# A change to a kernel

A Trainium2 kernel in raw Bass. Each change is traced through the code before it is run; then its result is given, and at the end why.

## The inputs

The reference program's inputs, by name, type and shape:

~~~text
x: float32 [16, 128, 128]
cond_64: float32 [16, 64]
mask_BxS_bf1: bool [16, 128]
L0_cond_wt: float32 [8, 128]
L0_cond_wg: float32 [8, 64]
L0_cond_w_gate: float32 [8, 128, 64]
L0_cond_w_up: float32 [8, 128, 64]
L0_cond_w_down: float32 [8, 64, 128]
L0_cond_sw_gate: float32 [128, 128]
L0_cond_sw_up: float32 [128, 128]
L0_cond_sw_down: float32 [128, 128]
L1_cond_g_norm: float32 [128]
L1_cond_Wq: float32 [128, 1024]
L1_cond_Wkv: float32 [128, 128]
L1_cond_q_scale: float32 [64]
L1_cond_k_scale: float32 [64]
L1_cond_null_attn_bias: float32 [16]
L1_cond_w0: float32 [1, 128]
L1_cond_b0: float32 [128]
L1_cond_g0: float32 [128]
L1_cond_w1: float32 [128, 128]
L1_cond_b1: float32 [128]
L1_cond_g1: float32 [128]
L1_cond_w2: float32 [128, 16]
L1_cond_b2: float32 [16]
L1_cond_Wout: float32 [1024, 128]
L1_cond_g_out: float32 [128]
~~~

## The kernel

This version passes the check below. Parts that the changes do not touch are left out, as marked.

~~~python
from contextlib import ExitStack
import numpy as np
import concourse.bass as bass
from concourse import mybir
F32 = mybir.dt.float32
BF16 = mybir.dt.bfloat16
F16 = mybir.dt.float16
U8 = mybir.dt.uint8
ALU = mybir.AluOpType
ACT = mybir.ActivationFunctionType
AX = mybir.AxisListType
B, T, H = 16, 128, 128
E, M = 8, 64
NH, D = 16, 64
EC = E * M // 128
MC = EC + 1
GB = 4
NG = B // GB
GT = GB * T
HG = 4
HGS = NH // HG
PAIRS = NH // 2
LN_EPS = 1e-5
NEG = -1e30
NORM_MIN = 1e-12
NORM_SCALE = 256.0
SLOPE = 0.01
REL = 2 * T - 1
C_IDENT, C_RANK, C_POS = 0, 128, 128 + B * E
C_FLIP, C_NSEL = C_POS + 1, C_POS + 129
CONST = C_NSEL + PAIRS * NH
C_FIRST, C_LAST = slice(0, C_FLIP), slice(C_FLIP, CONST)
ROWS = 6 * H + 2 * NH + 3 * D
def head_view(ap, g):
    v = ap.rearrange("p (G i r) -> p G r i", G=NH // 8, r=2)
    return v[:, g // 2, g % 2, :]
def build(nc, a, out):
    ctx = ExitStack()
    with ctx:
        def sb(name, shape, dt=F32):
            return ctx.enter_context(nc.sbuf_tensor(name, shape, dt))
        def psum(name, shape, dt=F32):
            return ctx.enter_context(nc.psum_tensor(name, shape, dt))
        def sem(name):
            return ctx.enter_context(nc.semaphore(name))
# ... lines 46 to 64 left out
        b2, nullb = (rows[:, 6 * H + k * NH:6 * H + (k + 1) * NH] for k in range(2))
        nkrow, qrow, krow = (rows[:, 6 * H + 2 * NH + k * D:6 * H + 2 * NH + (k + 1) * D] for k in range(3))
        cond = sb("cond", [B, D])
        wtT = sb("wtT", [128, E])
# ... lines 69 to 71 left out
        gnorm = sb("gnorm", [128, 1])
        qsc = sb("qsc", [128, 1])
        ksc = sb("ksc", [128, 1])
        ksc8 = sb("ksc8", [128, 1])
        nvcol = sb("nvcol", [128, 1])
        nvblk = sb("nvblk", [128, PAIRS, NH])
        nvw = sb("nvw", [NH, H])
        frs = sb("frs", [128, D])
        nulls = sb("nulls", [128, 8])
        w1 = sb("w1", [128, H])
        w2 = sb("w2", [128, NH])
# ... lines 83 to 111 left out
        fro = sb("fro", [128, 8])
# ... lines 113 to 117 left out
        nmr = sb("nmr", [128, 1])
        k2 = sb("k2", [128, D])
        qT = sb("qT", [128, PAIRS, T])
        kT = sb("kT", [128, T])
# ... lines 122 to 143 left out
        scratch = nc.dram_tensor("relbias_scratch", (NH, REL), F32, kind="Internal").ap()
        l_pos, l_route, l_moe, l_att, l_mask = (sem(n) for n in (
            "l_pos", "l_route", "l_moe", "l_att", "l_mask"))
        l_rows, l_late = sem("l_rows"), sem("l_late")
        l_x = [sem(f"l_x{g}") for g in range(NG)]
        d_rel, d_bias, d_out = sem("d_rel"), sem("d_bias"), sem("d_out")
        one = {n: sem(n) for n in (
            "p_wt", "p_gl", "p_xT", "p_lg", "p_cT", "p_h1T", "p_h1", "p_h2T", "p_rel", "p_relT", "p_nvw", "p_bias", "p_xnT",
            "a_e1", "a_e2", "a_r1", "a_exp", "a_ln", "a_var", "a_nk", "a_bias", "a_xT", "a_cT", "a_xnT", "a_hT", "a_relT", "a_wo", "g_nvblk", "g_nk", "v_fror", "v_nkrow",
            "v_wt", "v_gl", "v_gld", "v_xT", "v_d", "v_cp", "v_cT", "v_hs", "v_hg", "v_hT", "v_relT", "v_var", "v_xn",
            "v_xnT", "v_nk", "v_nv", "v_nvw", "v_wkvn", "v_lnp", "v_ones", "v_fro", "v_wo", "p_fro", "a_fro", "g_mask")}
        v_set, a_set = sem("v_set"), sem("a_set")
        m_gate, m_up, m_cb, m_d, m_lk, m_hu, m_h, m_x1, m_st, m_sq, m_vr, m_sd, m_nt, m_xn = (sem(n) for n in (
# ... lines 157 to 169 left out
        def settle(engine):
            engine.sem_inc(settled, 1)
        def live(m):
            return not isinstance(m, int) or 0 <= m < B
        def later(m):
            return not isinstance(m, int) or m > 0
        def projected(m):
            return bk[0] if isinstance(m, int) and m == B - 1 else bk[5]
        @block.sync
        def _(sp):
            def load(dst, src, s):
                sp.dma_start(dst, src).then_inc(s, 16)
# ... lines 182 to 184 left out
            for g in range(NG):
                load(xa[:, g * GB:(g + 1) * GB, :], a["x"][g * GB:(g + 1) * GB].rearrange("b t h -> t b h"), l_x[g])
                if g == 1:
                    early = slice(0, 3 * H)
                    load(rows[:, early], a["p_rows"][:, early].to_broadcast([128, 3 * H]), l_rows)
            load(w1[:], a["L1_cond_w1"], l_pos)
            late = slice(3 * H, ROWS)
            load(rows[:, late], a["p_rows"][:, late].to_broadcast([128, ROWS - 3 * H]), l_pos)
            for dst, ex, sh in ((wg, "L0_cond_w_gate", "L0_cond_sw_gate"), (wu, "L0_cond_w_up", "L0_cond_sw_up")):
                load(dst[:, 0:EC, :].rearrange("p c (e m) -> p (c e) m", m=M), a[ex].rearrange("e h m -> h e m"), l_moe)
# ... lines 195 to 204 left out
            for half in range(2):
                hs = slice(half * D, (half + 1) * D)
                load(qsc[hs], a["L1_cond_q_scale"].rearrange("(n o) -> n o", o=1), l_att)
                load(ksc[hs], a["L1_cond_k_scale"].rearrange("(n o) -> n o", o=1), l_att)
                load(nvcol[hs], a["cond_64"][1:2, :].rearrange("o n -> n o"), l_att)
            load(masku[:], a["mask"].rearrange("(o b) t -> o b t", o=1).to_broadcast([128, B, T]), l_mask)
# ... lines 211 to 217 left out
            def store(m):
                sp.wait_ge(g_o, 2 * m + 2)
                sp.dma_start(out[bass.ds(m, 1)].rearrange("o t h -> (o t) h"), ores[:]).then_inc(d_out, 16)
# ... lines 221 to 223 left out
        L_ROUTE, L_POS, L_LATE, L_MOE, L_ATT = 16 * 3, 16 * 2, 16 * 2, 16 * 7, 16 * 10
        GATE, UP = (bk[1], bk[2], bk[1], bk[2], bk[0]), (bk[3], bk[4], bk[3], bk[4], bq[:, 1, :])
        CB, Y = bk[5], bq[:, 0, :]
        def filled(q, c):
            return c + 2 if isinstance(q, int) and q == 0 and c in (2, 3) else MC * q + c + 1
        @block.tensor
        def _(pe):
# ... lines 231 to 235 left out
            def logits(g):
                pe.wait_ge(one["a_xT"], g + 1)
                for b in range(g * GB, (g + 1) * GB):
                    last = mm(bk[5][:, b * E:(b + 1) * E], xT[:, b * T:(b + 1) * T], wtT[:], start=False,
                              stop=(b == B - 1), skip_group_check=True)
                if g == NG - 1:
                    last.then_inc(one["p_lg"], 1)
            pe.wait_ge(one["v_wt"], 3)
            mm(bk[0][0:B, 64:64 + E], condT[:], wgT[:], start=True, stop=True).then_inc(one["p_gl"], 1)
            for g in range(NG):
# ... lines 246 to 249 left out
                if g == 0:
                    pe.wait_ge(one["v_gld"], 1)
                    pe.wait_ge(one["v_ones"], 1)
                    mm(bk[5][:, 0:B * E], ones[0:B, :], gl[:].rearrange("p b e -> p (b e)"), start=True, stop=False,
                       skip_group_check=True)
                else:
                    if g == 3:
                        pe.wait_ge(one["v_hT"], 1)
                        pe.wait_ge(l_pos, L_POS)
                        mm(bk[0][:, 0:H], phT[:], w1[:], start=True, stop=True).then_inc(one["p_h1"], 1)
                    logits(g - 1)
                if g == 2:
                    pe.wait_ge(one["v_hs"], 1)
                    tr(bk[0][:, 0:H], ph[:, 0, :], ident).then_inc(one["p_h1T"], 1)
            logits(NG - 1)
            def gate_up(q, c):
                x_q = xT[:, bass.ds(q * GT, GT)]
                first = isinstance(q, int) and q == 0
                if c in (2, 3):
                    read = MC * q + c - 1
                elif not first:
                    read = MC * q if c == EC else MC * q - 2 + c
                if c in (2, 3) or not first:
                    pe.wait_ge(m_lk, read)
                mm(GATE[c][:], wg[:, c, :], x_q, start=True, stop=True).then_inc(m_gate, 1)
                if c in (2, 3) or not first:
                    pe.wait_ge(m_hu, read)
                mm(UP[c][:], wu[:, c, :], x_q, start=True, stop=True).then_inc(m_up, 1)
            def coefficients(q, c):
                if c > 0 or not isinstance(q, int) or q > 0:
                    pe.wait_ge(m_h, EC * q + c)
                settle(pe)
                mm(CB[:], esel[:, c, :], cT[:, bass.ds(q * GT, GT)], start=True, stop=True).then_inc(m_cb, 1)
            def down(q, c):
                if c < EC:
                    pe.wait_ge(m_h, EC * q + c + 1)
                else:
                    pe.wait_ge(m_hu, MC * q + MC)
                if c == 0:
                    if not isinstance(q, int) or q > 0:
                        pe.wait_ge(m_x1, q)
                    mm(Y, zrow[:, 0:128], zrow[:], start=True, stop=False, skip_group_check=True)
                for i in range(GB):
                    last = mm(Y[:, i * H:(i + 1) * H], hh[:, c, i * T:(i + 1) * T], wd[:, c, :],
                              start=False, stop=(c == MC - 1), skip_group_check=True)
                last.then_inc(m_d, 1)
            pe.wait_ge(l_moe, L_MOE)
            gate_up(0, 0)
            pe.wait_ge(l_late, L_LATE)
            pe.wait_ge(one["v_hs"], 2)
            tr(Y[:, 0:H], ph[:, 0, :], ident).then_inc(one["p_h2T"], 1)
            gate_up(0, 1)
            pe.wait_ge(one["a_hT"], 1)
            mm(Y[:, 0:NH], phT[:], w2[:], start=True, stop=True).then_inc(one["p_rel"], 1)
            x_0 = xT[:, 0:GT]
            mm(GATE[EC][:], wg[:, EC, :], x_0, start=True, stop=True).then_inc(m_gate, 1)
            pe.wait_ge(one["v_relT"], 1)
            mm(Y[0:NH, 0:T], rel[:], flip, start=True, stop=True).then_inc(one["p_relT"], 1)
            mm(UP[EC][:], wu[:, EC, :], x_0, start=True, stop=True).then_inc(m_up, 1)
            pe.wait_ge(one["v_cp"], 1)
            pe.wait_ge(one["a_relT"], 1)
            for b in range(B):
                dst = (CB[:], Y)[b // 8].bitcast(BF16)
                last = tr(dst[0:3 * E, (b % 8) * T:(b % 8 + 1) * T], cp[:, b].rearrange("p s e -> p (s e)"), identb[:])
                if b % 8 == 7:
                    last.then_inc(one["p_cT"], 1)
            pe.wait_ge(one["a_cT"], 3)
            coefficients(0, 0)
            pe.wait_ge(one["a_fro"], 1)
            mm(Y[:, 0:1], ones[:], fro[:, 1:2], start=True, stop=True).then_inc(one["p_fro"], 1)
            coefficients(0, 1)
            gate_up(0, 2)
            coefficients(0, 2)
            pe.wait_ge(one["v_fro"], 1)
            down(0, 0)
            gate_up(0, 3)
            coefficients(0, 3)
            down(0, 1)
            down(0, 2)
            with pe.Fori(1, NG) as q:
                for c in range(MC):
                    gate_up(q, c)
                    if c < EC:
                        coefficients(q, c)
                    if c >= 2:
                        down(q, c - 2)
                    else:
                        down(q - 1, c + 3)
            down(NG - 1, 3)
            down(NG - 1, 4)
            SB, PTB, OB, MB, XB = (bk[0], bk[1]), bk[2], bk[3], bk[4], bk[5]
            def scores(m, g):
                if not live(m):
                    return
                if g < 2:
                    pe.wait_ge(c_kT, m + 1)
                else:
                    pe.wait_ge(c_qT, 2 * m + 2)
                if later(m) or g >= 2:
                    pe.wait_ge(e_s, 4 * m + g - 1)
                half = slice(D * (g % 2), D * (g % 2) + D)
                for i in range(HG):
                    last = mm(SB[g % 2][:, i * T:(i + 1) * T], qT[half, HG * (g // 2) + i, :], kT[half, :],
                              start=True, stop=True)
                last.then_inc(t_s, 1)
            def probs_T(m, g):
                if not live(m):
                    return
                pe.wait_ge(c_exp, 4 * m + g + 1)
                if later(m) or g >= 1:
                    pe.wait_ge(e_pl, 4 * m + g)
                for i in range(HG):
                    last = tr(PTB[:, i * T:(i + 1) * T], pr[:, g % 2, i, :], ident)
                last.then_inc(t_pT, 1)
            def values(m, g):
                if not live(m):
                    return
                pe.wait_ge(e_pl, 4 * m + g + 1)
                if g == 0:
                    pe.wait_ge(g_v, 2 * m + 2)
                if later(m) or g >= 1:
                    pe.wait_ge(e_on, 4 * m + g)
                for i in range(HG):
                    o = OB[:, i * (D + 1):(i + 1) * (D + 1)]
                    mm(o, pTh[:, g % 2, i, :], vaug[:, 0, :], start=True, stop=False)
                    mm(o, pTh[:, g % 2, i, :], vaug[:, 1, :], start=False, stop=False)
                    last = mm(o, pTl[:, g % 2, i, :], vaug[:, 0, :], start=False, stop=True)
                last.then_inc(t_av, 1)
            def queries(m, half):
                if not live(m):
                    return
                if half == 0:
                    pe.wait_ge(g_xn, m + 1)
                mm(bq[:, half, :], xnb[:], wq[:, half * 512:(half + 1) * 512], start=True, stop=True).then_inc(t_q, 1)
            def keys_values(m):
                if not live(m):
                    return
                mm(MB[:, 0:NH + 2 * D], xnb[:], wkvn[:], start=True, stop=True).then_inc(t_kv, 1)
            def queries_T(m, half):
                if not live(m):
                    return
                pe.wait_ge(e_qh, 2 * m + half + 1)
                for c in range(4):
                    cc = 4 * half + c
                    last = tr(bq[:, half, c * T:(c + 1) * T], qh[:, 2 * cc:2 * cc + 2, :].rearrange("p h d -> p (h d)"),
                              ident)
                last.then_inc(t_qT, 1)
            def keys_T(m):
                if not live(m):
                    return
                pe.wait_ge(c_kk, m + 1)
                tr(MB[:, 0:T], kk[:].rearrange("p r d -> p (r d)"), ident).then_inc(t_kT, 1)
            def outputs_T(m, half):
                if not live(m):
                    return
                pe.wait_ge(e_on, 4 * m + 2 * half + 2)
                if half == 1:
                    pe.wait_ge(c_oT, 2 * m + 1)
                elif later(m):
                    pe.wait_ge(c_out, m)
                for c in range(4 * half, 4 * half + 4):
                    last = tr(XB[:, (c % 4) * T:(c % 4 + 1) * T], on[:, 2 * c:2 * c + 2, :].rearrange("p h d -> p (h d)"),
                              ident)
                last.then_inc(t_oT, 1)
            def null_weights_T(m):
                if not live(m):
                    return
                if live(m + 2):
                    pe.wait_ge(c_kv, m + 3)
                else:
                    pe.wait_ge(c_kT, B)
                tr(MB[0:NH, 256:256 + T], an[:], ident).then_inc(t_anT, 1)
            def project(m):
                if not live(m):
                    return
                pe.wait_ge(c_oT, 2 * m + 2)
                pe.wait_ge(c_anT, m + 1)
                for c in range(PAIRS):
                    mm(XB[:, 0:H], oT[:, c, :], wo[:, c, :], start=(c == 0), stop=False)
                mm(XB[:, 0:H], anT[:], nvw[:], start=False, stop=True).then_inc(t_out, 1)
# ... lines 430 to 453 left out
            def normalised_T(g, bank):
                pe.wait_ge(m_xn, g + 2)
                for i in range(GB):
                    last = tr(bank[:, i * T:(i + 1) * T], xc[:, g * GB + i, :], ident)
                last.then_inc(one["p_xnT"], 1)
            def biases(g):
                if g >= 2:
                    pe.wait_ge(one["a_bias"], g - 1)
                mm((bk[0], bk[5])[g % 2][:], flip, biasr[:, g * HG:(g + 1) * HG, :].rearrange("p i t -> p (i t)"),
                   start=True, stop=True).then_inc(one["p_bias"], 1)
# ... lines 464 to 472 left out
            pe.wait_ge(one["v_wkvn"], 1)
            queries(0, 0)
            queries(0, 1)
            keys_values(0)
            biases(2)
            biases(3)
            pe.wait_ge(one["a_xnT"], 1)
            pe.wait_ge(one["g_nvblk"], 1)
            pe.wait_ge(one["a_wo"], 2)
            for c in range(PAIRS):
                last = mm(SB[1][0:NH, 0:H], nvblk[:, c, :], wo[:, c, :], start=(c == 0), stop=(c == PAIRS - 1))
            last.then_inc(one["p_nvw"], 1)
            queries_T(0, 0)
            keys_T(0)
            queries_T(0, 1)
            pe.wait_ge(one["a_bias"], HGS)
            scores(0, 0)
            pe.wait_ge(one["a_xnT"], NG - 1)
            pe.wait_ge(one["v_nvw"], 1)
            normalised_T(NG - 1, XB)
            scores(0, 1)
            scores(0, 2)
            step(0)
            pe.wait_ge(one["a_xnT"], NG)
            step(1)
            with pe.Fori(2, B - 1) as n:
                step(n)
            step(B - 1)
            last_half = PAIRS // 2
            outputs_T(B - 1, 0)
            values(B - 1, 3)
            pe.wait_ge(c_oT, 2 * B - 1)
            for c in range(last_half):
                mm(projected(B - 1)[:, 0:H], oT[:, c, :], wo[:, c, :], start=(c == 0), stop=False)
            outputs_T(B - 1, 1)
            null_weights_T(B - 1)
            pe.wait_ge(c_oT, 2 * B)
            pe.wait_ge(c_anT, B)
            for c in range(last_half, PAIRS):
                mm(projected(B - 1)[:, 0:H], oT[:, c, :], wo[:, c, :], start=False, stop=False)
            mm(projected(B - 1)[:, 0:H], anT[:], nvw[:], start=False, stop=True).then_inc(t_out, 1)
        @block.scalar
        def _(act):
            fn = nc.scalar.activation
            nc.scalar.preload_act_table_set("natural_log_exp_and_others")
            def rsqrt_seed(dst, tmp, src, s, base):
                fn(tmp, src, ACT.Ln).then_inc(s, 1)
                act.wait_ge(s, base + 1)
                fn(dst, tmp, ACT.Exp, scale=-0.5).then_inc(s, 1)
            def x_T(g):
                act.wait_ge(one["p_xT"], g + 1)
                fn(xT[:, g * GT:(g + 1) * GT], bk[1 + g][:], ACT.Copy).then_inc(one["a_xT"], 1)
            def deviation(k):
                act.wait_ge(one["v_lnp"], k)
                rsqrt_seed(pstat[:, 11:12], pstat[:, 10:11], pstat[:, 8:9], one["a_r1"], 2 * k - 2)
            def silu(k):
                act.wait_ge(one["v_hg"], k)
                fn(ph[:, 2, :], ph[:, 1, :], ACT.Exp, scale=-1.0).then_inc(one["a_e1"], 1)
            x_T(0)
            deviation(1)
            x_T(1)
            silu(1)
            x_T(2)
            x_T(3)
            deviation(2)
            silu(2)
            act.wait_ge(one["v_d"], 1)
            fn(rt[:, 1], rt[:, 0], ACT.Exp, scale=0.5).then_inc(one["a_exp"], 1)
            act.wait_ge(one["p_h2T"], 1)
            fn(phT[:], bq[:, 0, 0:H], ACT.Copy).then_inc(one["a_hT"], 1)
            act.wait_ge(l_moe, L_MOE)
            fn(esel[:], eself[:], ACT.Copy).then_inc(one["a_cT"], 1)
            def gate(q, c):
                act.wait_ge(m_gate, filled(q, c))
                if not isinstance(q, int):
                    act.wait_ge(m_hu, MC * q - MC + c + 1)
                fn(gs[:, c, :], GATE[c][:], ACT.Copy, scale=SLOPE).then_inc(m_gs, 1)
            gate(0, 0)
            gate(0, 1)
            act.wait_ge(one["p_relT"], 1)
            fn(relT[:, 0:T], bq[0:NH, 0, 0:T], ACT.Copy).then_inc(one["a_relT"], 1)
            act.wait_ge(l_att, L_ATT)
            fn(frs[:], wkvn[:, NH + D:], ACT.Square, scale=gnorm[:, 0:1], accum_out=fro[:, 1:2]).then_inc(one["a_fro"], 1)
            for half in range(2):
                act.wait_ge(one["p_cT"], half + 1)
                fn(cT[:, half * 1024:(half + 1) * 1024], (bk[5][:], bq[:, 0, :])[half].bitcast(BF16)[0:3 * E, :],
                   ACT.Copy).then_inc(one["a_cT"], 1)
            gate(0, 2)
            gate(0, 3)
            act.wait_ge(one["v_fro"], 1)
            rsqrt_seed(fro[:, 4:5], fro[:, 3:4], fro[:, 2:3], one["a_fro"], 1)
            gate(0, 4)
            act.wait_ge(one["v_nk"], 1)
            rsqrt_seed(nulls[:, 2:3], nulls[:, 1:2], nulls[:, 0:1], one["a_nk"], 0)
            fn(wkvn[:, NH + D:], wkvn[:, NH + D:], ACT.Copy, scale=fro[:, 4:5]).then_inc(one["a_wo"], 1)
            act.wait_ge(one["v_fror"], 1)
            wo_all = wo[:].rearrange("p c n -> p (c n)")
            fn(wo_all, wo_all, ACT.Copy, scale=fro[:, 5:6]).then_inc(one["a_wo"], 1)
            def token_deviation(r):
                act.wait_ge(m_vr, 2 * r + 2)
                rsqrt_seed(rstd[:, 2, :], rstd[:, 1, :], rstd[:, 0, :], m_sd, 2 * r)
            with act.Fori(1, NG) as q:
                for c in range(MC):
                    gate(q, c)
                token_deviation(q - 1)
            PTB, OB, MB, XB = bk[2], bk[3], bk[4], bk[5]
            def exps(m, g):
                if not live(m):
                    return
                act.wait_ge(e_nm, 4 * m + g + 1)
                if later(m) or g >= 2:
                    act.wait_ge(t_pT, 4 * m + g - 1)
                hs = slice(HG * g, HG * g + HG)
                fn(pn[:, hs], pnd[:, hs], ACT.Exp)
                for i in range(HG):
                    last = fn(pr[:, g % 2, i, :], ssb[:, g % 2, i, :], ACT.Exp, bias=nm[:, HG * g + i:HG * g + i + 1])
                last.then_inc(c_exp, 1)
            def probs_T(m, g):
                if not live(m):
                    return
                act.wait_ge(t_pT, 4 * m + g + 1)
                fn(pTh[:, g % 2].rearrange("p i t -> p (i t)"), PTB[:], ACT.Copy).then_inc(c_pT, 1)
            def squared_queries(m, half):
                if not live(m):
                    return
                act.wait_ge(t_q, 2 * m + half + 1)
                fn(q2[:, 8 * half:8 * half + 8].rearrange("p h d -> p (h d)"), bq[:, half, :],
                   ACT.Square).then_inc(c_q2, 1)
            def keys_values(m):
                if not live(m):
                    return
                act.wait_ge(t_kv, m + 1)
                if later(m):
                    act.wait_ge(g_v, 2 * m)
                fn(kvs[:], MB[:, 0:NH + 2 * D], ACT.Copy).then_inc(c_kv, 1)
            def outputs_T(m, half):
                if not live(m):
                    return
                act.wait_ge(t_oT, 2 * m + half + 1)
                fn(oT[:, 4 * half:4 * half + 4, :].rearrange("p c t -> p (c t)"), XB[:], ACT.Copy).then_inc(c_oT, 1)
            def null_weights_T(m):
                if not live(m):
                    return
                act.wait_ge(t_anT, m + 1)
                fn(anT[:], MB[0:NH, 256:256 + T], ACT.Copy).then_inc(c_anT, 1)
            def norm_seeds(m):
                if not live(m):
                    return
                act.wait_ge(e_ss, m + 1)
                rsqrt_seed(nw[:, 0, :], lns[:], ss[:], c_lnq, 2 * m)
            def unit_keys(m):
                if not live(m):
                    return
                act.wait_ge(e_nq, 3 * m + 3)
                fn(kk[:], kvs[:, NH:NH + D].rearrange("p (o d) -> p o d", o=1).to_broadcast([128, 2, D]),
                   ACT.Copy, scale=nw[:, 2, NH:NH + 1]).then_inc(c_kk, 1)
            def keys_T(m):
                if not live(m):
                    return
                act.wait_ge(t_kT, m + 1)
                fn(kT[:], MB[:, 0:T], ACT.Copy, scale=ksc8[:, 0:1]).then_inc(c_kT, 1)
            def queries_T(m, half):
                if not live(m):
                    return
                act.wait_ge(t_qT, 2 * m + half + 1)
                fn(qT[:, 4 * half:4 * half + 4, :].rearrange("p c t -> p (c t)"), bq[:, half, :],
                   ACT.Copy).then_inc(c_qT, 1)
            def output_seed(m):
                if not live(m):
                    return
                act.wait_ge(e_var, m + 1)
                rsqrt_seed(onw[:, 2:3], onw[:, 1:2], onw[:, 0:1], c_lno, 2 * m)
            def output(m):
                if not live(m):
                    return
                act.wait_ge(e_mr, m + 1)
                fn(olin[:], projected(m)[:, 0:H], ACT.Identity, scale=onw[:, 4:5], bias=nmr[:, 0:1]).then_inc(c_out, 1)
# ... lines 650 to 672 left out
            def normalised_T(g, bank):
                act.wait_ge(one["p_xnT"], g + 1)
                fn(xT[:, g * GT:(g + 1) * GT], bank[:], ACT.Copy, scale=gnorm[:, 0:1]).then_inc(one["a_xnT"], 1)
            def biases(g):
                act.wait_ge(one["p_bias"], g + 1)
                fn(bias[:, g * HG:(g + 1) * HG, :].rearrange("p i t -> p (i t)"), (bk[0], bk[5])[g % 2][:],
                   ACT.Copy).then_inc(one["a_bias"], 1)
# ... lines 680 to 684 left out
            squared_queries(0, 1)
            keys_values(0)
            token_deviation(NG - 1)
            biases(2)
            norm_seeds(0)
            biases(3)
            unit_keys(0)
            queries_T(0, 0)
            keys_T(0)
            queries_T(0, 1)
            normalised_T(NG - 1, XB)
            step(0)
            step(1)
            with act.Fori(2, B - 1) as n:
                step(n)
            step(B - 1)
            step(B)
        @block.vector
        def _(dve):
            v = nc.vector
            done = [0]
            def link(*instrs):
                for ins in instrs:
                    ins.then_inc(v_set, 1)
                done[0] += len(instrs)
                dve.wait_ge(v_set, done[0])
            def newton(dst, y, x, t):
                link(v.tensor_tensor(t, y, y, ALU.mult))
                link(v.scalar_tensor_tensor(out=t, in0=t, scalar=-0.5, in1=x, op0=ALU.mult, op1=ALU.mult))
                link(v.scalar_tensor_tensor(out=dst, in0=t, scalar=1.5, in1=y, op0=ALU.add, op1=ALU.mult))
            v.memset(ones[:], 1.0).then_inc(one["v_ones"], 1)
            v.memset(zrow[:], 0.0)
            v.memset(vaug[:, 0, D:D + 1], 1.0)
            v.memset(vaug[:, 1, D:D + 1], 0.0)
            v.memset(relT[:, T:], NEG).then_inc(v_set, 1)
            done[0] += 1
            dve.wait_ge(one["p_wt"], 1)
            v.tensor_copy(wtT[:], bk[0][:, 0:E]).then_inc(one["v_wt"], 1)
            v.tensor_copy(wgT[:], bk[0][0:D, E:2 * E]).then_inc(one["v_wt"], 1)
            v.tensor_copy(condT[:], bk[0][0:D, 2 * E:2 * E + B]).then_inc(one["v_wt"], 1)
            link(v.tensor_copy(identb[:], ident))
            dve.wait_ge(one["p_gl"], 1)
            link(v.tensor_copy(rs[0:B, 0, 0:E], bk[0][0:B, 64:64 + E]))
            v.tensor_tensor(gl[:], rs[0:B, 0:1, 0:E].to_broadcast([B, B, E]),
                            ident[0:B, 0:B].rearrange("p (b o) -> p b o", o=1).to_broadcast([B, B, E]),
                            ALU.mult).then_inc(one["v_gld"], 1)
            h, hn, he = ph[:, 0, :], ph[:, 1, :], ph[:, 2, :]
            mean, dev = pstat[:, 6:7], pstat[:, 12:13]
            y0, y2, xv = pstat[:, 11:12], pstat[:, 13:14], pstat[:, 8:9]
            dve.wait_ge(l_rows, 16)
            link(v.scalar_tensor_tensor(out=h, in0=w0, scalar=pos, in1=b0, op0=ALU.mult, op1=ALU.add))
            def layer(k, g):
                link(v.bn_stats(pstat[:, 0:6], h))
                link(v.bn_aggr(pstat[:, 6:8], pstat[:, 0:6]))
                v.tensor_scalar(xv, pstat[:, 7:8], LN_EPS, None, ALU.add).then_inc(one["v_lnp"], 1)
                dve.wait_ge(one["a_r1"], 2 * k)
                newton(dev, y0, xv, y2)
                link(v.tensor_scalar(ph[:, 3, :], h, mean, dev, ALU.subtract, ALU.mult))
                v.tensor_tensor(hn, ph[:, 3, :], g, ALU.mult).then_inc(one["v_hg"], 1)
                dve.wait_ge(one["a_e1"], k)
                link(v.tensor_scalar(ph[:, 3, :], he, 1.0, None, ALU.add))
                link(v.reciprocal(he, ph[:, 3, :]))
                v.tensor_tensor(h, hn, he, ALU.mult).then_inc(one["v_hs"], 1)
            layer(1, g0)
            dve.wait_ge(one["p_h1T"], 1)
            v.tensor_copy(phT[:], bk[0][:, 0:H]).then_inc(one["v_hT"], 1)
            dve.wait_ge(one["p_h1"], 1)
            dve.wait_ge(l_pos, L_POS)
            link(v.tensor_tensor(h, bk[0][:, 0:H], b1, ALU.add))
            layer(2, g1)
            def by_batch(ap):
                return ap.rearrange("p (b o) -> p b o", o=1).to_broadcast([128, B, E])
            top1, top2, both, d2, ex = rt[:, 2], rt[:, 5], rt[:, 3], rt[:, 4], rt[:, 1]
            lg = bk[5][:, 0:B * E].rearrange("p (b e) -> p b e", e=E)
            dve.wait_ge(one["p_lg"], 1)
            link(v.tensor_reduce(rs[:, 1, :], lg, AX.X, ALU.max))
            link(v.tensor_tensor(top1, lg, by_batch(rs[:, 1, :]), ALU.is_equal))
            v.tensor_tensor(rt[:, 0], lg, by_batch(rs[:, 1, :]), ALU.subtract).then_inc(one["v_d"], 1)
            link(v.tensor_tensor(top1, top1, rank, ALU.mult))
            link(v.tensor_reduce(rs[:, 2, :], top1, AX.X, ALU.max))
            link(v.tensor_tensor(top1, top1, by_batch(rs[:, 2, :]), ALU.is_equal))
            link(v.scalar_tensor_tensor(out=d2, in0=top1, scalar=NEG, in1=lg, op0=ALU.mult, op1=ALU.add))
            link(v.tensor_reduce(rs[:, 3, :], d2, AX.X, ALU.max))
            link(v.tensor_tensor(top2, d2, by_batch(rs[:, 3, :]), ALU.is_equal))
            link(v.tensor_tensor(top2, top2, rank, ALU.mult))
            link(v.tensor_reduce(rs[:, 4, :], top2, AX.X, ALU.max))
            link(v.tensor_tensor(top2, top2, by_batch(rs[:, 4, :]), ALU.is_equal))
            link(v.tensor_tensor(both, top1, top2, ALU.add))
            dve.wait_ge(one["a_exp"], 1)
            link(v.tensor_tensor(rt[:, 6], both, ex, ALU.mult),
                 v.tensor_reduce(rs[:, 6, :], ex, AX.X, ALU.add))
            link(v.tensor_reduce(rs[:, 5, :], rt[:, 6], AX.X, ALU.add))
            dve.wait_ge(one["p_rel"], 1)
            v.tensor_tensor(rel[:], bq[:, 0, 0:NH], b2, ALU.add).then_inc(one["v_relT"], 1)
            link(v.scalar_tensor_tensor(out=rs[:, 7, :], in0=rs[:, 6, :], scalar=1e-20, in1=rs[:, 5, :],
                                        op0=ALU.mult, op1=ALU.add))
            link(v.reciprocal(rs[:, 0, :], rs[:, 7, :]))
            link(v.tensor_tensor(rt[:, 7], rt[:, 6], by_batch(rs[:, 0, :]), ALU.mult))
            link(v.tensor_copy(cp[:, :, 0, :], rt[:, 7]))
            link(v.tensor_tensor(rt[:, 0], rt[:, 7], cp[:, :, 0, :], ALU.subtract))
            link(v.tensor_copy(cp[:, :, 1, :], rt[:, 0]))
            v.tensor_tensor(cp[:, :, 2, :], rt[:, 0], cp[:, :, 1, :], ALU.subtract).then_inc(one["v_cp"], 1)
            def later_group(q):
                return not isinstance(q, int) or q > 0
            def leaky(q, c):
                dve.wait_ge(m_gs, MC * q + c + 1)
                v.tensor_tensor(gs[:, c, :], gs[:, c, :], GATE[c][:], ALU.max).then_inc(m_lk, 1)
            def weighted(q, c):
                dve.wait_ge(m_hu, MC * q + c + 1)
                dve.wait_ge(m_cb, EC * q + c + 1)
                if later_group(q):
                    dve.wait_ge(m_d, MC * q - MC + c + 1)
                v.tensor_tensor(hh[:, c, :], hub[:, c % 2, :], CB[:], ALU.mult).then_inc(m_h, 1)
            def gated(q, c):
                dve.wait_ge(m_up, filled(q, c))
                dve.wait_ge(m_lk, MC * q + c + 1)
                if c == EC and later_group(q):
                    dve.wait_ge(m_d, MC * q)
                dst = hub[:, c % 2, :] if c < EC else hh[:, c, :]
                v.tensor_tensor(dst, gs[:, c, :], UP[c][:], ALU.mult).then_inc(m_hu, 1)
            def groups_tokens(r):
                return xa[:, bass.ds(r * GB, GB), :], xc[:, bass.ds(r * GB, GB), :]
            def residual(r):
                x_r, _ = groups_tokens(r)
                dve.wait_ge(m_d, MC * r + MC)
                v.tensor_tensor(x_r, x_r, Y.rearrange("p (b h) -> p b h", b=GB), ALU.add).then_inc(m_x1, 1)
                dve.wait_ge(m_x1, r + 1)
                settle(dve)
                v.tensor_reduce(msum[:], x_r, AX.X, ALU.add).then_inc(m_st, 1)
            def centre(r):
                x_r, xc_r = groups_tokens(r)
                dve.wait_ge(m_st, 3 * r + 1)
                v.tensor_scalar(nmean[:], msum[:], 1.0 / H, None, ALU.mult).then_inc(m_st, 1)
                dve.wait_ge(m_st, 3 * r + 2)
                v.tensor_tensor(xc_r, x_r, nmean[:].rearrange("p (b o) -> p b o", o=1).to_broadcast([128, GB, H]),
                                ALU.subtract).then_inc(m_st, 1)
            def variance(r):
                dve.wait_ge(m_sq, r + 1)
                settle(dve)
                v.tensor_reduce(var[:], sq[:], AX.X, ALU.add).then_inc(m_vr, 1)
                dve.wait_ge(m_vr, 2 * r + 1)
                v.tensor_scalar(rstd[:, 0, :], var[:], 1.0 / H, LN_EPS, ALU.mult, ALU.add).then_inc(m_vr, 1)
            def deviation(r):
                dve.wait_ge(m_sd, 2 * r + 2)
                v.tensor_tensor(rstd[:, 1, :], rstd[:, 2, :], rstd[:, 2, :], ALU.mult).then_inc(m_nt, 1)
                dve.wait_ge(m_nt, 3 * r + 1)
                v.scalar_tensor_tensor(out=rstd[:, 1, :], in0=rstd[:, 1, :], scalar=-0.5, in1=rstd[:, 0, :],
                                       op0=ALU.mult, op1=ALU.mult).then_inc(m_nt, 1)
                dve.wait_ge(m_nt, 3 * r + 2)
                dve.wait_ge(m_xn, r + 1)
                v.scalar_tensor_tensor(out=rstd[:, 3, :], in0=rstd[:, 1, :], scalar=1.5, in1=rstd[:, 2, :],
                                       op0=ALU.add, op1=ALU.mult).then_inc(m_nt, 1)
            leaky(0, 0)
            gated(0, 0)
            leaky(0, 1)
            weighted(0, 0)
            gated(0, 1)
            dve.wait_ge(one["p_fro"], 1)
            v.tensor_scalar(fro[:, 2:3], bq[:, 0, 0:1], 1e-30, H * 2.0 ** -28, ALU.max, ALU.mult).then_inc(one["v_fro"], 1)
            weighted(0, 1)
            leaky(0, 2)
            gated(0, 2)
            weighted(0, 2)
            leaky(0, 3)
            gated(0, 3)
            weighted(0, 3)
            SCALE = 8.0 * NORM_SCALE * NORM_SCALE
            link(v.tensor_scalar(ksc8[:], ksc[:], qsc[:, 0:1], SCALE, ALU.mult, ALU.mult),
                 v.tensor_tensor_reduce(k2[:], nkrow, nkrow, 1.0, 0.0, ALU.mult, ALU.add, nulls[:, 3:4]))
            v.tensor_scalar(nulls[:, 0:1], nulls[:, 3:4], NORM_MIN ** 2, NORM_SCALE ** 2, ALU.max,
                            ALU.mult).then_inc(one["v_nk"], 1)
            leaky(0, 4)
            gated(0, 4)
            dve.wait_ge(one["a_fro"], 3)
            v.reciprocal(fro[:, 5:6], fro[:, 4:5]).then_inc(one["v_fror"], 1)
            dve.wait_ge(one["a_nk"], 2)
            link(v.tensor_tensor(qrow, qrow, krow, ALU.mult))
            newton(nulls[:, 4:5], nulls[:, 2:3], nulls[:, 0:1], nulls[:, 5:6])
            link(v.scalar_tensor_tensor(out=krow, in0=nkrow, scalar=nulls[:, 4:5], in1=qrow,
                                        op0=ALU.mult, op1=ALU.mult))
            v.tensor_scalar(nkrow, krow, SCALE, None, ALU.mult).then_inc(one["v_nkrow"], 1)
            with dve.Fori(1, NG) as q:
                for c in range(MC):
                    leaky(q, c)
                    gated(q, c)
                    if c < EC:
                        weighted(q, c)
                    if c == 1:
                        residual(q - 1)
                    if c == 2:
                        centre(q - 1)
                    if c == 3:
                        variance(q - 1)
                    if c == 4:
                        deviation(q - 1)
            SB, PTB, OB, XB = (bk[0], bk[1]), bk[2], bk[3], bk[5]
            def biased_scores(m, g):
                if not live(m):
                    return
                dve.wait_ge(t_s, 4 * m + g + 1)
                dve.wait_ge(g_bias, 4 * m + g + 1)
                if later(m) or g >= 2:
                    dve.wait_ge(c_exp, 4 * m + g - 1)
                settle(dve)
                for i in range(HG):
                    h = HG * g + i
                    last = v.tensor_tensor_reduce(ssb[:, g % 2, i, :], SB[g % 2][:, i * T:(i + 1) * T],
                                                  biasm[:, h, :], 1.0, -3e38, ALU.add, ALU.max, mx[:, h:h + 1])
                last.then_inc(e_s, 1)
            def maxima(m, g):
                if not live(m):
                    return
                hs = slice(HG * g, HG * g + HG)
                dve.wait_ge(e_s, 4 * m + g + 1)
                if g == 0:
                    dve.wait_ge(e_nl, 2 * m + 2)
                v.scalar_tensor_tensor(out=nm[:, hs], in0=mx[:, hs], scalar=-1.0, in1=nnl[:, 0, hs],
                                       op0=ALU.mult, op1=ALU.min).then_inc(e_mx, 1)
            def null_shifts(m, g):
                if not live(m):
                    return
                hs = slice(HG * g, HG * g + HG)
                dve.wait_ge(e_mx, 4 * m + g + 1)
                v.tensor_tensor(pnd[:, hs], nm[:, hs], nnl[:, 0, hs], ALU.subtract).then_inc(e_nm, 1)
            def low_part(m, g):
                if not live(m):
                    return
                dve.wait_ge(c_pT, 4 * m + g + 1)
                v.tensor_tensor(pTl[:, g % 2].rearrange("p i t -> p (i t)"), PTB[:],
                                pTh[:, g % 2].rearrange("p i t -> p (i t)"), ALU.subtract).then_inc(e_pl, 1)
            o_g = OB[:, 0:HG * (D + 1)].rearrange("p (i d) -> p i d", d=D + 1)
            def sums(m, g):
                if not live(m):
                    return
                dve.wait_ge(t_av, 4 * m + g + 1)
                v.tensor_tensor(den[:, 0, :], o_g[:, :, D], pn[:, HG * g:HG * g + HG], ALU.add).then_inc(e_dn, 1)
            def inverse_sums(m, g):
                if not live(m):
                    return
                dve.wait_ge(e_dn, 8 * m + 2 * g + 1)
                v.reciprocal(den[:, 1, :], den[:, 0, :]).then_inc(e_dn, 1)
            def attention(m, g):
                if not live(m):
                    return
                dve.wait_ge(e_dn, 8 * m + 2 * g + 2)
                v.tensor_tensor(head_view(an[:], g), pn[:, HG * g:HG * g + HG], den[:, 1, :], ALU.mult)
                on_g = on[:].rearrange("p (G i r) d -> p G r i d", G=2, r=2)[:, g // 2, g % 2]
                v.tensor_tensor(on_g, o_g[:, :, 0:D],
                                den[:, 1, :].rearrange("p (i o) -> p i o", o=1).to_broadcast([128, HG, D]),
                                ALU.mult).then_inc(e_on, 1)
            def query_norms(m, half):
                if not live(m):
                    return
                dve.wait_ge(c_q2, 2 * m + half + 1)
                v.tensor_reduce(ss[:, 8 * half:8 * half + 8], q2[:, 8 * half:8 * half + 8], AX.X,
                                ALU.add).then_inc(e_sq, 1)
            def key_norm(m):
                if not live(m):
                    return
                dve.wait_ge(c_kv, m + 1)
                v.tensor_tensor_reduce(k2[:], kvs[:, NH:NH + D], kvs[:, NH:NH + D], 1.0, 0.0, ALU.mult, ALU.add,
                                       ss[:, NH:NH + 1]).then_inc(e_sq, 1)
            def scaled_norms(m):
                if not live(m):
                    return
                dve.wait_ge(e_sq, 3 * m + 3)
                v.tensor_scalar(ss[:], ss[:], NORM_MIN ** 2, NORM_SCALE ** 2, ALU.max, ALU.mult).then_inc(e_ss, 1)
            def inverse_norms(m, part):
                if not live(m):
# ... lines 954 to 961 left out
                if part == 2:
                    dve.wait_ge(e_nq, 3 * m + 2)
                    v.scalar_tensor_tensor(out=nw[:, 2, :], in0=nw[:, 1, :], scalar=1.5, in1=nw[:, 0, :],
                                           op0=ALU.add, op1=ALU.mult).then_inc(e_nq, 1)
            def unit_queries(m, half):
                if not live(m):
                    return
                if half == 0:
                    dve.wait_ge(e_nq, 3 * m + 3)
                hs = slice(8 * half, 8 * half + 8)
                v.tensor_tensor(qh[:, hs], bq[:, half, :].rearrange("p (h d) -> p h d", d=D),
                                nw[:, 2, hs].rearrange("p (h o) -> p h o", o=1).to_broadcast([128, 8, D]),
                                ALU.mult).then_inc(e_qh, 1)
            def null_logits(m):
                if not live(m):
                    return
                v.scalar_tensor_tensor(out=nnl[:, 1, :], in0=kvs[:, 0:NH], scalar=-1.0, in1=nw[:, 2, 0:NH],
                                       op0=ALU.mult, op1=ALU.mult).then_inc(e_nl, 1)
            def biased_null_logits(m):
                if not live(m):
                    return
                dve.wait_ge(e_nl, 2 * m + 1)
                order = "p (G i r) -> p G r i"
                for G in range(2):
                    last = v.tensor_tensor(nnl[:, 0, :].rearrange("p (G r i) -> p G r i", G=2, r=2)[:, G],
                                           nnl[:, 1, :].rearrange(order, G=2, r=2)[:, G],
                                           nullb.rearrange(order, G=2, r=2)[:, G], ALU.subtract)
                last.then_inc(e_nl, 1)
            def output_sums(m):
                if not live(m):
                    return
                dve.wait_ge(t_out, m + 1)
                v.bn_stats(ost[:], projected(m)[:, 0:H]).then_inc(e_st, 1)
            def output_variance(m):
                if not live(m):
                    return
                dve.wait_ge(e_st, 2 * m + 1)
                settle(dve)
                v.bn_aggr(omv[:], ost[:]).then_inc(e_st, 1)
# ... lines 1001 to 1043 left out
            dve.wait_ge(one["g_nk"], 1)
            v.tensor_reduce(wkvn[:, 0:NH], q2[:], AX.X, ALU.add).then_inc(one["v_wkvn"], 1)
            residual(NG - 1)
            centre(NG - 1)
# ... lines 1048 to 1080 left out
        def _(pool):
            g_ = nc.gpsimd
            pool.sem_inc(m_xn, 1)
            pool.wait_ge(l_mask, 16)
            g_.tensor_scalar(maskb[:], masku[:], -1.0, -NEG, ALU.add, ALU.mult).then_inc(one["g_mask"], 1)
            pool.wait_ge(l_att, L_ATT)
            pool.wait_ge(l_late, L_LATE)
            pool.wait_ge(one["a_fro"], 3)
            g_.tensor_scalar(nvblk[:].rearrange("p c h -> p (c h)"), nsel, nvcol[:, 0:1], fro[:, 4:5], ALU.mult,
                             ALU.mult).then_inc(one["g_nvblk"], 1)
            pool.wait_ge(one["v_nkrow"], 1)
            g_.tensor_tensor(q2[:], wq[:].rearrange("p (h d) -> p h d", d=D),
                             nkrow.rearrange("p (o d) -> p o d", o=1).to_broadcast([128, NH, D]),
                             ALU.mult).then_inc(one["g_nk"], 1)
            def squares(r):
                pool.wait_ge(m_st, 3 * r + 3)
                xc_r = xc[:, bass.ds(r * GB, GB), :]
                settle(pool)
                g_.tensor_tensor(sq[:], xc_r, xc_r, ALU.mult).then_inc(m_sq, 1)
# ... lines 1100 to 1106 left out
            def tokens(m):
                if not live(m):
                    return
                if later(m):
                    pool.wait_ge(t_kv, m)
                settle(pool)
                g_.tensor_copy(xnb[:], xT[:, bass.ds(m * T, T)]).then_inc(g_xn, 1)
            def masked_bias(m, g):
                if not live(m):
                    return
                if later(m):
                    pool.wait_ge(e_s, 4 * m - 3 + g)
                hs = slice(HG * g, HG * g + HG)
                settle(pool)
                g_.tensor_tensor(biasm[:, hs, :], bias[:, hs, :], maskb[:, bass.ds(m, 1), :].to_broadcast([128, HG, T]),
                                 ALU.add).then_inc(g_bias, 1)
            def batch_values(m):
                if not live(m):
                    return
                pool.wait_ge(c_kv, m + 1)
                if later(m):
                    pool.wait_ge(t_av, 4 * m)
                settle(pool)
                g_.tensor_copy(vaug[:, 0, 0:D], kvs[:, NH + D:NH + 2 * D]).then_inc(g_v, 1)
                pool.wait_ge(g_v, 2 * m + 1)
                g_.tensor_tensor(vaug[:, 1, 0:D], kvs[:, NH + D:NH + 2 * D], vaug[:, 0, 0:D],
                                 ALU.subtract).then_inc(g_v, 1)
            def output(m):
# ... lines 1135 to 1137 left out
                settle(pool)
                g_.tensor_scalar(onw[:, 0:1], omv[:, 1:2], LN_EPS, None, ALU.add).then_inc(e_var, 1)
                pool.wait_ge(c_lno, 2 * m + 2)
                g_.tensor_tensor(onw[:, 3:4], onw[:, 2:3], onw[:, 2:3], ALU.mult).then_inc(e_no, 1)
# ... lines 1142 to 1144 left out
                settle(pool)
                g_.tensor_scalar(onw[:, 3:4], onw[:, 5:6], -0.5, 1.5, ALU.mult, ALU.add).then_inc(e_no, 1)
                pool.wait_ge(e_no, 4 * m + 3)
                if later(m):
# ... lines 1149 to 1159 left out
                g_.tensor_tensor(ores[:], osc[:], xa[:, bass.ds(m, 1), :].rearrange("p o h -> p (o h)"),
                                 ALU.add).then_inc(g_o, 1)
            def step(n):
                p, x = n - 1, n + 1
                tokens(x)
                masked_bias(n, 3)
                batch_values(n)
                masked_bias(x, 0)
                masked_bias(x, 1)
                masked_bias(x, 2)
                output(p)
# ... lines 1171 to 1185 left out
_INS = ["x", "cond_64", "mask_BxS_bf1", "L0_cond_w_gate", "L0_cond_w_up", "L0_cond_w_down", "L0_cond_sw_gate",
        "L0_cond_sw_up", "L0_cond_sw_down", "L1_cond_g_norm", "L1_cond_Wq", "L1_cond_Wkv", "L1_cond_q_scale",
        "L1_cond_k_scale", "L1_cond_w1", "L1_cond_w2", "L1_cond_Wout"]
def shape_constants():
# ... lines 1190 to 1197 left out
    rank = np.tile(np.arange(E, 0, -1, dtype=np.float32), (128, B))
# ... lines 1199 to 1203 left out
def packed(inputs):
    names = ("L1_cond_w0", "L1_cond_b0", "L1_cond_g0", "L1_cond_b1", "L1_cond_g1", "L1_cond_g_out", "L1_cond_b2",
             "L1_cond_null_attn_bias")
    vectors = [inputs[n].reshape(-1) for n in names]
    vectors += [inputs["cond_64"][0], inputs["L1_cond_q_scale"], inputs["L1_cond_k_scale"]]
    return {
        "p_rows": np.concatenate(vectors).reshape(1, ROWS),
        "p_router": np.concatenate([inputs["L0_cond_wt"], inputs["L0_cond_wg"]], axis=1),
    }
def kernel(**inputs):
# ... lines 1214 to 1220 left out
    for name, v in named:
# ... lines 1222 to 1224 left out
        aps[name] = nc.dram_tensor(f"in_{name}", v.shape, _mybir.dt.from_np(v.dtype), kind="ExternalInput").ap()
    aps["mask"] = aps["mask_BxS_bf1"]
    out = nc.dram_tensor("out_0", (B, T, H), F32, kind="ExternalOutput").ap()
# ... lines 1228 to 1231 left out
~~~

## The check

Each version is built for the chip and then run in the instruction-level simulator with its race detector on. The run must end, and the outputs must be finite and agree with the reference within bounds. A version can fail by a data race, a semaphore race, a deadlock, NaN or inf, wrong values, a read of memory that it has not written, or a refusal by the build. The simulator fills memory that was never written with NaN and refuses most reads of bytes that still belong to an earlier tile. The race detector takes semaphore waits and drains, with what follows from them, as order. Queue order serves between TensorE's matmuls and transposes, except in the row-tile case below; on another engine it does not order a compute instruction's write after an earlier compute instruction's read, whatever the distance. It also counts as data races, when nothing orders them, two engines on one PSUM bank and 32-partition quadrant, reads included; two matmuls from different row tiles of one tiling mode into one bank and quadrant; and two Pool instructions in which different Q7 cores both read or both write the same 16 partitions, the cores being counted from each operand's start partition. A wait on an engine's compute instruction covers its earlier compute instructions. Most reads of SBUF or PSUM bytes last written under another tensor's name are refused, padding included.

## Change 1, to the kernel above

~~~diff
--- before.py
+++ after.py
@@ -313,12 +313,13 @@
                 last = tr(dst[0:3 * E, (b % 8) * T:(b % 8 + 1) * T], cp[:, b].rearrange("p s e -> p (s e)"), identb[:])
                 if b % 8 == 7:
                     last.then_inc(one["p_cT"], 1)
+            pe.wait_ge(one["a_cT"], 2)
+            coefficients(0, 0)
             pe.wait_ge(one["a_cT"], 3)
-            coefficients(0, 0)
             pe.wait_ge(one["a_fro"], 1)
             mm(Y[:, 0:1], ones[:], fro[:, 1:2], start=True, stop=True).then_inc(one["p_fro"], 1)
+            gate_up(0, 2)
             coefficients(0, 1)
-            gate_up(0, 2)
             coefficients(0, 2)
             pe.wait_ge(one["v_fro"], 1)
             down(0, 0)
@@ -536,6 +537,8 @@
             x_T(3)
             deviation(2)
             silu(2)
+            act.wait_ge(one["v_nk"], 1)
+            rsqrt_seed(nulls[:, 2:3], nulls[:, 1:2], nulls[:, 0:1], one["a_nk"], 0)
             act.wait_ge(one["v_d"], 1)
             fn(rt[:, 1], rt[:, 0], ACT.Exp, scale=0.5).then_inc(one["a_exp"], 1)
             act.wait_ge(one["p_h2T"], 1)
@@ -562,8 +565,7 @@
             act.wait_ge(one["v_fro"], 1)
             rsqrt_seed(fro[:, 4:5], fro[:, 3:4], fro[:, 2:3], one["a_fro"], 1)
             gate(0, 4)
-            act.wait_ge(one["v_nk"], 1)
-            rsqrt_seed(nulls[:, 2:3], nulls[:, 1:2], nulls[:, 0:1], one["a_nk"], 0)
+            act.wait_ge(one["a_fro"], 3)
             fn(wkvn[:, NH + D:], wkvn[:, NH + D:], ACT.Copy, scale=fro[:, 4:5]).then_inc(one["a_wo"], 1)
             act.wait_ge(one["v_fror"], 1)
             wo_all = wo[:].rearrange("p c n -> p (c n)")
@@ -748,8 +750,12 @@
             layer(1, g0)
             dve.wait_ge(one["p_h1T"], 1)
             v.tensor_copy(phT[:], bk[0][:, 0:H]).then_inc(one["v_hT"], 1)
+            dve.wait_ge(l_pos, L_POS)
+            link(v.tensor_tensor_reduce(k2[:], nkrow, nkrow, 1.0, 0.0, ALU.mult, ALU.add, nulls[:, 3:4]),
+                 v.tensor_tensor(qrow, qrow, krow, ALU.mult))
+            v.tensor_scalar(nulls[:, 0:1], nulls[:, 3:4], NORM_MIN ** 2, NORM_SCALE ** 2, ALU.max,
+                            ALU.mult).then_inc(one["v_nk"], 1)
             dve.wait_ge(one["p_h1"], 1)
-            dve.wait_ge(l_pos, L_POS)
             link(v.tensor_tensor(h, bk[0][:, 0:H], b1, ALU.add))
             layer(2, g1)
             def by_batch(ap):
@@ -849,16 +855,12 @@
             gated(0, 3)
             weighted(0, 3)
             SCALE = 8.0 * NORM_SCALE * NORM_SCALE
-            link(v.tensor_scalar(ksc8[:], ksc[:], qsc[:, 0:1], SCALE, ALU.mult, ALU.mult),
-                 v.tensor_tensor_reduce(k2[:], nkrow, nkrow, 1.0, 0.0, ALU.mult, ALU.add, nulls[:, 3:4]))
-            v.tensor_scalar(nulls[:, 0:1], nulls[:, 3:4], NORM_MIN ** 2, NORM_SCALE ** 2, ALU.max,
-                            ALU.mult).then_inc(one["v_nk"], 1)
+            link(v.tensor_scalar(ksc8[:], ksc[:], qsc[:, 0:1], SCALE, ALU.mult, ALU.mult))
             leaky(0, 4)
             gated(0, 4)
             dve.wait_ge(one["a_fro"], 3)
             v.reciprocal(fro[:, 5:6], fro[:, 4:5]).then_inc(one["v_fror"], 1)
             dve.wait_ge(one["a_nk"], 2)
-            link(v.tensor_tensor(qrow, qrow, krow, ALU.mult))
             newton(nulls[:, 4:5], nulls[:, 2:3], nulls[:, 0:1], nulls[:, 5:6])
             link(v.scalar_tensor_tensor(out=krow, in0=nkrow, scalar=nulls[:, 4:5], in1=qrow,
                                         op0=ALU.mult, op1=ALU.mult))
~~~

### Trace

1. The diff, hunk by hunk.
 - PE: `coefficients(0, 0)` moves behind a new `a_cT` >= 2, with `a_cT` >= 3 after it. `gate_up(0, 2)` moves ahead of `coefficients(0, 1)`. Touched: bk[5], `Y`, bk[1], bk[3], `cT`, `esel`.
 - ACT: the `nulls` seed (`v_nk`, `a_nk`) moves up behind `silu(2)`.
 - ACT: the old seed goes, and `a_fro` >= 3 appears before the `wkvn` scaling.
 - DVE: the `l_pos` wait moves ahead of `p_h1`. The `k2`/`nulls` reduce, the `qrow` product and the `v_nk` producer move before `layer(2, g1)`.
 - DVE: those leave the late place; `ksc8` stays.

2. Does `a_cT` >= 2 cover what `coefficients(0, 0)` reads? ACT increments `a_cT` for `esel` (1), `cT[:, 0:1024]` (2) and `cT[:, 1024:2048]` (3). The matmul reads `esel[:, 0, :]` and `cT[:, 0:512]`, both written by count 2. The half still being written is columns 1024 and up. All increments come from ACT, whose queue is strict FIFO, so 3 cannot stand in for 2.

3. Banks at that moment. The matmul writes bk[5]. ACT's half 0 read of bk[5] is what raised the count to 2, and its half 1 read is on `bq[:, 0, :]`, another bank. DVE's reads of `lg` in bk[5] precede `v_cp`, which PE waited for. The `p_fro` matmul overwrites `Y` only after `a_cT` >= 3, when ACT has left that bank. The Trainium skill's PSUM page makes the collision a matter of bank and quadrant, and no pair shares one here.

4. `gate_up(0, 2)`: read = 0 + 2 - 1 = 1. `m_lk` >= 1 means `leaky(0, 0)` has left bk[1]; `m_hu` >= 1 means `gated(0, 0)` has left bk[3]. Neither needs `m_h`. The order of `m_gate` increments stays c = 0, 1, 4, 2, 3, so `filled(0, 2)` = 4 and `filled(0, 3)` = 5 still name the right fills; `m_up` likewise.

5. Can the new PE order block? DVE runs `leaky(0, 0)`, `gated(0, 0)`, `leaky(0, 1)`, then `weighted(0, 0)` on `m_cb` >= 1, which `coefficients(0, 0)` has given. `gated(0, 1)` follows, then `p_fro`, issued by PE before `gate_up(0, 2)`. `coefficients(0, 1)` needs `m_h` >= 1, already reachable, and that wait frees bk[5]. `weighted(0, 1)` gets `m_cb` 2, then `coefficients(0, 2)` gets `m_h` 2. No cycle. The `hub` reuse in `gated(0, 2)` still follows `m_cb` >= 2, which implies `m_h` >= 1. The Fori trips at q = 1 to 3 start from unchanged totals.

6. Moved DVE block: are `nkrow`, `qrow`, `krow` loaded? They lie past 6H in `rows`, inside the `late` slice, whose DMA raises `l_pos`. `L_POS` = 32 needs both `w1` and this load in full. PE waits for `l_pos` only after `v_hT`, which DVE has already sent, so the earlier wait holds up nobody whom the load needs.

7. Hazards within that block. The `link` pair writes `k2`, `nulls[:, 3:4]` and `qrow`; the second instruction reads nothing that the first writes. `link` waits for both, then `tensor_scalar` reads `nulls[:, 3:4]`. The later `krow` and `nkrow` overwrites follow linked reads. `newton` reads `nulls[:, 0:1]` after many linked DVE instructions, so it is complete. `done` is a build-time count and follows the increments in both places.

8. ACT's early seed: `v_nk` comes before `v_hg` 2 in DVE's order, and `silu(2)` already needed that, so it cannot block. `a_nk` goes 1, 2 as before, inside the Ln and Exp table set. Columns 1 and 2 of `nulls` have no other writer printed.

9. What did the removed ACT block order? The Copy reads `fro[:, 4:5]`, the preceding Exp's result, and the old `a_nk` >= 1 covered that Exp. Without a wait this would be an unordered read of a scalar operand. The new `a_fro` >= 3 names exactly that Exp: the square gives 1, the Ln 2, the Exp 3. It also covers the earlier Square's read of `wkvn[:, NH + D:]` before the in-place write. The `wo` scaling keeps `v_fror`, whose producer itself waits for `a_fro` 3.

10. `ksc8` reads `ksc` and `qsc` with no direct `l_att` wait. DVE passed `p_fro`, PE passed `a_fro` 1 and ACT passed `l_att`, so the chain holds. Its link is still in place, and later use is far behind. `rsqrt_seed` for `fro` writes columns 3 and 4, DVE writes 2 and 5: disjoint.

11. Weighing: no operand has changed engine or memory, no semaphore total differs, and no bank pair overlaps. The riskiest new access is PE's read of `cT` while ACT writes its other half, closed by `pe.wait_ge(one["a_cT"], 2)`. Next is the `fro[:, 4:5]` scalar, closed by `act.wait_ge(one["a_fro"], 3)`. The forecast is a pass.

Verdict before the run: it passes the check (chance of passing: 93 in 100).

### Result

The version passed the check.

## Why change 1 passed

A near version failed with a data race:

~~~text
RaceCondition: Single-core race (core 0)
READ(fro) without proper synchronization with prior op WRITE(fro) which is Activation instruction #25, but this READ is only synchronized with Activation instructions through #24.
Prior Instruction I-1081 : ACT Activation wait:S[a_fro]>=2 out=[dt.float32@fro_set+4:[[8, 128], [1, 1]]] in=[dt.float32@fro_set+3:[[8, 128], [1, 1]], 0, -0.5, 0] func=ActivationFunctionType.Exp  update:S[a_fro]++1
Current Instruction I-1084 : ACT Activation out=[dt.float32@wkvn_set+80:[[144, 128], [1, 64]]] in=[dt.float32@wkvn_set+80:[[144, 128], [1, 64]], 0, dt.float32@fro_set+4:[[8, 128], [1, 1]], 0] func=ActivationFunctionType.Copy  update:S[a_wo]++1
~~~

From that version to this one:

~~~diff
--- before.py
+++ after.py
@@ -566,4 +566,5 @@
             rsqrt_seed(fro[:, 4:5], fro[:, 3:4], fro[:, 2:3], one["a_fro"], 1)
             gate(0, 4)
+            act.wait_ge(one["a_fro"], 3)
             fn(wkvn[:, NH + D:], wkvn[:, NH + D:], ACT.Copy, scale=fro[:, 4:5]).then_inc(one["a_wo"], 1)
             act.wait_ge(one["v_fror"], 1)
~~~

The change moves the `nulls` seed away from between `gate(0, 4)` and the `wkvn` Copy. That Copy takes `scale=fro[:, 4:5]`, written by the Exp in `rsqrt_seed(fro[:, 4:5], fro[:, 3:4], fro[:, 2:3], one["a_fro"], 1)`. In the passing kernel the seed's inner wait, `a_nk` >= 1 on its Ln, stood after that Exp. A wait on an engine's compute instruction covers its earlier compute instructions, so it ordered the Exp too.

The moved seed no longer does this. `act.wait_ge(one["a_fro"], 3)` takes over: the Square gives 1, the Ln 2, the Exp 3.

The near version lacks only that line. Its message names I-1081, the Exp with `wait:S[a_fro]>=2`, as Activation #25, and I-1084, the Copy, as synchronised only through #24, which is the Ln. `gate(0, 4)` between them waits on PE's `m_gate`, which says nothing about the Exp.

The deciding rule, that ACT's queue order does not make a write visible to a later read, comes from the check and the message. The Trainium skill's VectorE page reports a stale ScalarE accumulator output used as the next op's `scale`. Here an ACTIVATE stands between and the producer is a plain output, so harm on a chip is unclear and not run.

The trace in hindsight. The forecast was right. Step 9 decided it: it found that the removed block's `a_nk` >= 1 had covered the Exp, and counted `a_fro` to 3. The near version's run confirms that account. Step 11 ranked PE's read of `cT` above the `fro` scalar; the near run shows the `fro` read failing when its wait is absent, while no run removes the `a_cT` >= 2 wait. The pass settles, for the simulator, the doubts of steps 4 and 5 about the new PE order and of steps 6 to 8 about the earlier loads and seed. Step 6 counts two `l_pos` loads in the printed lines, which matches `16 * 2`; some of the load list is left out.

To carry over. When a block with an internal wait is moved out from between two ScalarE instructions, check whether that wait also ordered an earlier result that a later instruction reads as `scale`, and count the replacement wait up to the producer's own increment.
